# A change to a kernel

A Trainium2 kernel in raw Bass. Each change is traced through the code before it is run; then its result is given, and at the end why.

## The inputs

The reference program's inputs, by name, type and shape:

~~~text
x: float32 [4, 512, 512]
ctx_1024: float32 [4, 1601, 256]
pos_1xS: int32 [1, 512]
mask_BxS_ik0: int32 [4, 512]
L0_xattn_W_mem: float32 [512, 256]
L0_xattn_W_gate: float32 [512, 1024]
L0_xattn_b_gate: float32 [512]
L0_xattn_norm_w: float32 [512]
L1_xattn_ln_in_w: float32 [512]
L1_xattn_ln_post_attn_w: float32 [512]
L1_xattn_ln_post_cross_w: float32 [512]
L1_xattn_v_qkv: float32 [512, 1536]
L1_xattn_l_qkv: float32 [512, 1536]
L1_xattn_v_dense: float32 [512, 512]
L1_xattn_l_dense: float32 [512, 512]
L1_xattn_cq_w: float32 [512, 256]
L1_xattn_ckv_w: float32 [256, 512]
L1_xattn_cdense_w: float32 [256, 512]
L1_xattn_v_gate: float32 [512, 1376]
L1_xattn_v_up: float32 [512, 1376]
L1_xattn_v_down: float32 [1376, 512]
L1_xattn_l_gate: float32 [512, 1376]
L1_xattn_l_up: float32 [512, 1376]
L1_xattn_l_down: float32 [1376, 512]
~~~

## The kernel

This version passes the check below. Parts that the changes do not touch are left out, as marked.

~~~python
import concourse.bass as bass
from concourse import mybir
from contextlib import ExitStack
B, S, D = 4, 512, 512
KEYS, E = 1601, 256
P = 128
DT, ET, ST = D // P, E // P, S // P
KT = -(-KEYS // P)
KEY_TILES = [(i * P, min(P, KEYS - i * P)) for i in range(KT)]
KEY_BANKS = [(i * S, min(S, KEYS - i * S)) for i in range(-(-KEYS // S))]
KPAD = KEYS + KEYS % 2
NH, HD, CHD = 16, 32, 16
# ... lines 13 to 18 left out
def program(nc, t, out):
# ... lines 20 to 24 left out
    ones_d = scratch("ones_rows", [NH // 2, KPAD])
    k_heads_d = scratch("cross_k_by_part", [B, 2, ET * P, KPAD])
    q_heads_d = scratch("cross_q_by_part", [B, 2, ET * P, S])
    sums_d, shift_d = scratch("sums_by_head", [2, 4, S]), scratch("shift_by_head", [2, 4 * ST, P])
    inverse_d = scratch("inverse_sums", [2, P, NH // 4 * ST])
    v_heads_d = scratch("cross_v_by_group", [B, NH // 4, P, KT, 4, CHD + 1])
    w12_d = scratch("w_mem_gate", [E, D])
    h_d = scratch("stream_after_attention", [B, P, DT, S])
    qs_d, ks_d = scratch("self_q_by_part", [B, 2, D, S]), scratch("self_k_by_part", [B, 2, D, S])
    vs_d = scratch("self_v_by_group", [B, NH // 4, P, ST, P])
    att_d = scratch("self_rows_by_batch", [B, P, NH // 4, S])
    gated_d = scratch("stream_after_gate", [B, P, DT, S])
    early_d = scratch("early_v_by_batch", [B, 1, 1], i32)
    keep_d = scratch("keep_expert_by_token", [2, B, S])
    with ExitStack() as keep:
# ... lines 40 to 63 left out
        def stage(names):
            ctx = ExitStack()
            sems = [ctx.enter_context(nc.semaphore(n)) for n in names.split()]
            return ctx, sems
        ctx, sems = stage("s_one s_const s_st s_pos s_hot s_tab s_w s_ms s_wm s_w12 s_w12c")
        s_one, s_const, s_st, s_pos, s_hot, s_tab, s_w, s_ms, s_wm, s_w12, s_w12c = sems
        with ctx:
# ... lines 71 to 79 left out
            with nc.Block() as block:
                @block.sync
                def _(sp):
# ... lines 83 to 89 left out
                    sp.wait_ge(s_one, 1)
                    sp.dma_start(ones_d, ones_big[:, :]).then_inc(s_st, 16)
# ... lines 92 to 103 left out
                def _(dve):
# ... lines 105 to 108 left out
                    nc.vector.memset(ones_big[:, :], 1.0).then_inc(s_one, 1)
# ... lines 110 to 112 left out
                    nc.vector.tensor_scalar(wrap[:, :], posf[:, :], 0.0, float(S), ALU.is_lt, ALU.mult).then_inc(s_hot, 1)
# ... lines 114 to 120 left out
                    nc.vector.tensor_scalar(neg_ident[:, :], ident[:, :], -1.0, None, ALU.mult)
# ... lines 122 to 128 left out
                    nc.vector.tensor_tensor(out=w_both[:, :], in0=cols[:, 0, :], in1=cols[:, 1, :], op=ALU.mult)
# ... lines 130 to 155 left out
        def split_w(dve, n, s_loaded, s_high, s_split, s_used, rows=P, width=512):
            raw, hi, lo = (x[0:rows, n % k, 0:width] for x, k in ((w_raw, RAW), (w_hi, SPLIT), (w_lo, SPLIT)))
            dve.wait_ge(s_loaded[n % RAW], 16 * (n // RAW + 1))
            if n >= SPLIT:
                dve.wait_ge(s_used, n - SPLIT + 1)
# ... lines 161 to 175 left out
        def memory_attention(b, early, cn, xh, xl, early_v):
            NB = len(KEY_BANKS)
            NU = DT + ET * NB
# ... lines 179 to 187 left out
            with ctx:
# ... lines 189 to 194 left out
                shift = sb("shift", [P, ST, P], f32r, ctx=ctx)
# ... lines 196 to 204 left out
                with nc.Block() as block:
# ... lines 206 to 248 left out
                    def _(dve):
# ... lines 250 to 261 left out
                        for q in range(ST):
# ... lines 263 to 267 left out
                            nc.vector.tensor_scalar(shift[:, q, :], neg_ident[:, :], row_max[:, q:q + 1], None,
                                                    ALU.mult).then_inc(s["s_dg"], 1)
# ... lines 270 to 273 left out
                        nc.vector.tensor_tensor(out=keep_expert[:, 1, 0:S - 1], in0=one[:, 0:S - 1], in1=one[:, 1:S],
                                                op=ALU.mult).then_inc(s["s_k"], 1)
                        dve.wait_ge(s["s_k"], 3)
                        nc.vector.tensor_scalar(keep_expert[:, 0, :], keep_expert[:, 1, :], -1.0, 1.0, ALU.mult, ALU.add)
# ... lines 278 to 284 left out
                        nc.vector.reciprocal(rq[:, :], ps[:, 7, 0:ST]).then_inc(s["s_cn"], 1)
# ... lines 286 to 289 left out
                        for e in range(ET):
                            nc.vector.tensor_tensor(out=tmp[:, e, :], in0=unscaled[:, e, :], in1=ps[:, 6, :], op=ALU.mult)\
# ... lines 292 to 302 left out
                    def _(pe):
# ... lines 304 to 326 left out
                        def scores(kt):
# ... lines 328 to 331 left out
                            nc.tensor.matmul(bank, ones_r[:, 0:kn], shift[:, :, :].rearrange("p a n -> p (a n)"),
# ... lines 333 to 371 left out
        class Norm:
# ... lines 373 to 404 left out
            def apply(self, dve):
                s, rs, outs, full = self.s, self.rs, self.outs, self.full
                dve.wait_ge(s["s_ex"], 1)
                if self.NS == 2:
                    nc.vector.tensor_tensor(out=self.sums2[:, :], in0=rs[0], in1=rs[0], op=ALU.mult).then_inc(s["s_rs"], 1)
                    dve.wait_ge(s["s_ss"], 2)
                    dve.wait_ge(s["s_rs"], 1)
                    nc.vector.tensor_tensor(out=self.sums2[:, :], in0=self.sums2[:, :], in1=ps[:, self.bank + 1, :],
                                            op=ALU.mult).then_inc(s["s_rs"], 1)
                    for k in range(DT):
                        nc.vector.scalar_tensor_tensor(out=h[:, k, :], in0=h[:, k, :], scalar=cols[:, 0, k:k + 1],
                                                       in1=rs[0], op0=ALU.mult, op1=ALU.mult).then_inc(s["s_nh"], 1)
# ... lines 417 to 419 left out
                if len(outs) == 2:
                    for e in range(2):
                        nc.vector.tensor_tensor(out=self.kept[:, e, :], in0=rs[-1], in1=keep_expert[:, e, :],
                                                op=ALU.mult).then_inc(s["s_kp"], 1)
# ... lines 424 to 426 left out
                for n in range(len(tiles) + 1):
                    if n < len(tiles):
# ... lines 429 to 431 left out
                        nc.vector.scalar_tensor_tensor(out=full[:, n % 2, :], in0=h[:, k, :],
                                                       scalar=cols[:, self.w, k:k + 1], in1=by[e],
                                                       op0=ALU.mult, op1=ALU.mult).then_inc(s["s_n"], 1)
# ... lines 435 to 440 left out
        STACK = 3 * HD
        def gate_qkv(b, early, cn, early_v):
            names = ("s_c s_b s_eg s_g s_x s_xh s_xl s_sq s_sum s_ss s_rs s_tab s_h s_qf s_rot s_t1 s_rp s_rh s_rl s_rc s_rcc "
                     "s_vn s_up " + WSEMS)
# ... lines 445 to 453 left out
            with ctx:
# ... lines 455 to 465 left out
                with nc.Block() as block:
                    @block.sync
                    def _(sp):
                        for n in range(3 * G):
                            g, e, k = n // G, n % G // DT, n % DT
                            load_w(sp, n, weights[e][k * P:(k + 1) * P, g * D:(g + 1) * D], wl, s["s_ws"])
                            if n == RAW - 1:
                                sp.dma_start(keep_d[:, b, :].rearrange("e (a n) -> a e n", a=1), keep_expert[0:1, :, :])\
                                    .then_inc(s["s_up"], 16)
                                sp.dma_start(early_d[b], early_v[:, :]).then_inc(s["s_up"], 16)
                        sp.wait_ge(s["s_h"], DT)
                        sp.dma_start(gated_d[b], h[:, :, :]).then_inc(s["s_up"], 16)
                        for c in range(2 * DT):
                            dst, k = qs_d if c < DT else ks_d, c % DT
                            for part, rows, ready in ((0, hi, "s_rh"), (1, lo, "s_rl")):
                                sp.wait_ge(s[ready], c + 1)
                                sp.dma_start(dst[b, part, k * P:(k + 1) * P, :], rows[c].bitcast(f32)).then_inc(s["s_up"], 16)
                        sp.wait_ge(s["s_vn"], ST)
                        for g in range(NH // 4):
                            sp.dma_start(vs_d[b, g], v_nat[:, :, g * P:(g + 1) * P]).then_inc(s["s_up"], 16)
                        sp.wait_ge(s["s_up"], 16 * (3 + 4 * DT + NH // 4))
# ... lines 487 to 523 left out
                    def _(pool):
# ... lines 525 to 531 left out
                        for c in range(2 * DT):
# ... lines 533 to 537 left out
                            nc.gpsimd.tensor_tensor(out=t1[:, c % 2, :], in0=plain[:, c, :], in1=cos_r, op=ALU.mult)\
                                .then_inc(s["s_t1"], 1)
                    @block.vector
                    def _(dve):
# ... lines 542 to 548 left out
                        def fuse(j):
                            dve.wait_ge(s["s_eg"], j + 1)
                            dve.wait_ge(s["s_b"], j + 1)
                            nc.vector.tensor_tensor(out=eg[:, j, :], in0=eg[:, j, :], in1=ps[:, MC_BANKS[j], :], op=ALU.mult)\
# ... lines 553 to 556 left out
                        def mask_x(n):
# ... lines 558 to 562 left out
                            nc.vector.scalar_tensor_tensor(out=full[:, n % 2, :], in0=h[:, k, :], scalar=w_both[:, k:k + 1],
                                                           in1=keep_expert[:, e, :], op0=ALU.mult, op1=ALU.mult).then_inc(s["s_x"], 1)
# ... lines 565 to 569 left out
                        def second_sums():
                            dve.wait_ge(s["s_rs"], 2)
                            nc.vector.tensor_tensor(out=rs1[:, :], in0=rs0[:, :], in1=rs0[:, :], op=ALU.mult).then_inc(s["s_tab"], 1)
                            dve.wait_ge(s["s_ss"], 2)
                            dve.wait_ge(s["s_tab"], 1)
                            nc.vector.tensor_tensor(out=rs1[:, :], in0=rs1[:, :], in1=ps[:, bank[1], :], op=ALU.mult)\
                                .then_inc(s["s_tab"], 1)
                        def tables():
                            dve.wait_ge(s["s_rs"], 4)
                            nc.vector.tensor_tensor(out=rs1[:, :], in0=rs1[:, :], in1=rs0[:, :], op=ALU.mult).then_inc(s["s_tab"], 1)
                            dve.wait_ge(s["s_tab"], 3)
                            nc.vector.tensor_tensor(out=cos_r, in0=cos_t[:, :], in1=rs1[:, :], op=ALU.mult).then_inc(s["s_tab"], 1)
                            nc.vector.tensor_tensor(out=sin_r, in0=sin_t[:, :], in1=rs1[:, :], op=ALU.mult).then_inc(s["s_tab"], 1)
# ... lines 583 to 607 left out
                        for k in range(DT):
                            nc.vector.scalar_tensor_tensor(out=h[:, k, :], in0=h[:, k, :], scalar=cols[:, 0, k:k + 1],
                                                           in1=rs0[:, :], op0=ALU.mult, op1=ALU.mult).then_inc(s["s_h"], 1)
                        for n in range(2 * G, 2 * G + 2):
                            split(n)
                        for c in range(2 * DT + 1):
                            if c < 2 * DT:
# ... lines 615 to 617 left out
                                nc.vector.tensor_tensor(out=t2[:, c % 2, :], in0=ps[:, GATE_BANKS[c % 4], :], in1=sin_r,
                                                        op=ALU.mult).then_inc(s["s_rp"], 1)
# ... lines 620 to 700 left out
                                project(n, t0)
                        for_v_tokens(early_v, run)
                clear(sems)
        def self_side_work(groups, steps, maxima, lead):
            feed = [("max", 0, i) for i in range(maxima)] + [("turn", 0)]
            for g in range(1, groups):
                units = [("max", g, i) for i in range(maxima)]
                feed += units[:2] + [("turn", g - 1)] * (g > 1) + units[2:]
            feed.append(("turn", groups - 1))
            first = maxima + 1 + lead
            start, feed, given, by_step = feed[:first], feed[first:], 0, []
            for v in range(groups * steps):
                g, i = divmod(v, steps)
                now = [("flip", g - 1)] if g and i == 8 else []
                due = -(-(v + 1) * (maxima + 1) // steps)
                while feed and given < due:
# ... lines 717 to 728 stand in the diff
            GB, SCALE = NH // 4, float(HD) ** -0.5
            NG = B * GB
            max_units = [(0, 0, 4), (1, 0, 2), (1, 2, 2)] + [(q, j, 1) for q in (2, 3) for j in range(4)]
            score_units = [(kt, j, 1) for kt in (0, 1) for j in range(4)] + [(2, 0, 2), (2, 2, 2), (3, 0, 4)]
            NU = len(score_units)
            ends = {i: kt for i, (kt, j, n) in enumerate(score_units) if j + n == 4}
            start, by_step = self_side_work(NG, NU, len(max_units), 8)
            order = start + [o for now in by_step for o in now]
            banked = [o for o in order if o[0] in ("max", "turn")]
            place = {o: n for n, o in enumerate(banked)}
            VALUES, SUMS, SCORES = 3, 4, 5
            with ctx:
                k_r, q_r = sb("k_ring", [P, RING * 4, S], f32r, ctx=ctx), sb("q_ring", [P, RING * 4, S], f32r, ctx=ctx)
                v_r = sb("v_ring", [P, RING, ST, P], ctx=ctx)
                row_max = sb("row_max_s", [P, 2, 4, ST], ctx=ctx)
                shift = sb("shift_s", [4 * ST, 2, P], f32r, ctx=ctx)
                pT = sb("pT_s", [P, 3, 4, S], ctx=ctx)
                osb, att = sb("osb_s", [P, 2, 2, S], ctx=ctx), sb("att_s", [P, 2, S], ctx=ctx)
                sums, rq = sb("sums_s", [P, 4 * ST], ctx=ctx), sb("rq_s", [P, 4 * ST], ctx=ctx)
                rq_rows = sb("rq_rows_s", [P, S], ctx=ctx)
                def heads_of(bank, n, width):
                    return bank[:, 0:n * width].rearrange("p (j k) -> p j k", j=n)
# ... lines 751 to 759 stand in the diff
                            for ring, src, parts in ((q_r, qs_d, (0, 0, 1)), (k_r, ks_d, (0, 1, 0))):
# ... lines 761 to 778 stand in the diff
                            pool.wait_ge(s["s_ro"], 16 * (2 * g + 1))
                            if g:
                                pool.wait_ge(s["s_rq"], g)
                            pool.dma_start(sums[:, :], sums_d[g % 2].rearrange("j (c n) -> (j c) n", n=4 * ST)).then_inc(s["s_rs"], 16)
                        def scale_rows(g):
                            pool.wait_ge(s["s_rq"], g + 1)
                            pool.dma_start(inverse_d[g % 2], rq[:, :]).then_inc(s["s_ro"], 16)
                            pool.wait_ge(s["s_ro"], 16 * (2 * g + 2))
                            if g:
                                pool.wait_ge(s["s_at"], g)
                            for j in range(4):
                                pool.dma_start(rq_rows[j * HD:(j + 1) * HD, :],
                                               inverse_d[g % 2, j * HD:(j + 1) * HD, :].rearrange("(o c) n -> o (c n)", o=1)
                                               .broadcast_to((HD, S))).then_inc(s["s_rb"], 16)
                            pool.wait_ge(s["s_rb"], 64 * (g + 1))
                            if g >= 2:
                                pool.wait_ge(s["s_up"], 16 * (g - 1))
                            nc.gpsimd.tensor_tensor(out=att[:, g % 2, :], in0=osb[:, g % 2, 0, :], in1=rq_rows[:, :], op=ALU.mult)\
# ... lines 797 to 813 stand in the diff
                            act.wait_ge(s["s_pv"], ST * (g + 1))
                            if g >= 2:
                                act.wait_ge(s["s_at"], g - 1)
                            nc.scalar.activation(osb[:, g % 2, :, :], ps[:, VALUES:SUMS + 1, :], ACT.Copy).then_inc(s["s_ob"], 1)
                        for v in range(NG * NU):
                            g, i = divmod(v, NU)
                            kt, j, n = score_units[i]
                            u, width = g * ST + kt, S - kt * P
                            act.wait_ge(s["s_sc"], v + 1)
                            if u >= 3 and j == 0:
                                act.wait_ge(s["s_pv"], u - 2)
                            nc.scalar.activation(pT[:, u % 3, j:j + n, 0:width], heads_of(ps[:, SCORES + v % 3, :], n, width),
                                                 ACT.Exp, scale=SCALE).then_inc(s["s_exp"], 1)
                            if g and i == 2:
                                keep_sums(g - 1)
                        keep_sums(NG - 1)
                    @block.vector
                    def _(dve):
                        for o in order:
                            g = o[1]
                            if o[0] == "flip":
                                dve.wait_ge(s["s_rs"], 16 * (g + 1))
                                if g:
                                    dve.wait_ge(s["s_ro"], 32 * g)
                                nc.vector.reciprocal(rq[:, :], sums[:, :]).then_inc(s["s_rq"], 1)
                            else:
                                n = place[o]
                                bank = ps[:, n % 3, :]
                                if o[0] == "turn" and g >= 2:
                                    dve.wait_ge(s["s_so"], 16 * (g - 1))
                                dve.wait_ge(s["s_fill"], n + 1)
                                if o[0] == "max":
                                    q, j, heads = max_units[o[2]]
                                    nc.vector.tensor_reduce(out=row_max[:, g % 2, j:j + heads, q],
                                                            in_=heads_of(bank, heads, (q + 1) * P), axis=AX.X, op=ALU.max)\
# ... lines 849 to 854 stand in the diff
                            if o not in place:
                                return
                            n, g = place[o], o[1]
                            bank = ps[:, n % 3, :]
                            if n >= 3:
                                pe.wait_ge(s["s_used"], n - 2)
                            if o[0] == "max":
                                q, j, heads = max_units[o[2]]
                                width, cut, at = (q + 1) * P, slice(q * P, (q + 1) * P), 4 * (g % RING) + j
                                if o[2] == 0:
                                    pe.wait_ge(s_kq[g % RING], 16 * KQ_LOADS * (g // RING + 1))
                                nc.tensor.matmul(heads_of(bank, heads, width)[:, :, cut], ident_b[:, :], mask_qk[:, 0:heads, :],
                                                 start=True, stop=False, skip_group_check=True)
                                for m in range(heads):
                                    last = nc.tensor.matmul(bank[:, m * width:(m + 1) * width], q_r[0:STACK, at + m, cut],
                                                            k_r[0:STACK, at + m, 0:width], start=False, stop=m == heads - 1,
                                                            skip_group_check=True)
                            else:
                                pe.wait_ge(s["s_used"], place["max", g, len(max_units) - 1] + 1)
# ... lines 874 to 877 left out
                        def scores(v):
# ... lines 879 to 882 left out
                            if v == 0:
                                pe.wait_ge(s["s_one"], 16)
                            if i == 0:
                                pe.wait_ge(s["s_sh"], 16 * (g + 1))
# ... lines 887 to 890 left out
                            for m in range(heads):
                                last = nc.tensor.matmul(bank[:, m * width:(m + 1) * width], k_r[0:STACK + 1, at + m, cut],
                                                        q_r[0:STACK + 1, at + m, kt * P:S], start=False, stop=m == heads - 1,
                                                        skip_group_check=True)
                            last.then_inc(s["s_sc"], 1)
                        def values(v):
# ... lines 897 to 902 left out
                            if kt == 0:
                                pe.wait_ge(s_vr[g % RING], 16 * (g // RING + 1))
                                if g:
                                    pe.wait_ge(s["s_ob"], g)
                            for m in range(4):
                                nc.tensor.matmul(ps[m * HD:(m + 1) * HD, VALUES, kt * P:S],
                                                 v_r[:, g % RING, kt, m * HD:(m + 1) * HD], pT[:, u % 3, m, 0:width],
# ... lines 910 to 918 left out
                        for v in range(NG * NU):
                            todo = [o for o in by_step[v] if o in place]
# ... lines 921 to 930 left out
        def add_projection(b, tiles, early_v):
# ... lines 932 to 936 left out
            with ctx:
                att, own = sb("att_in", [P, DT, S], ctx=ctx), sb("own", [P, 2, 2, S], ctx=ctx)
                ah, al = (sb(f"att_{n}", [P, 2, DT, S], f32r, ctx=ctx) for n in ("h", "l"))
                with nc.Block() as block:
                    @block.sync
                    def _(sp):
                        for k in range(DT):
                            sp.dma_start(att[:, k, :], att_d[b, :, k, :]).then_inc(s["s_att"], 16)
# ... lines 945 to 968 left out
                    def _(dve):
                        def mask_rows(n):
# ... lines 971 to 975 left out
                            nc.vector.tensor_tensor(out=own[:, k % 2, e, :], in0=att[:, k, :], in1=keep_expert[:, e, :],
                                                    op=ALU.mult).then_inc(s["s_own"], 1)
# ... lines 978 to 1001 left out
        def cross_projections(b):
            names = "s_c s_th s_tl s_k s_h s_l s_v s_vc s_q s_qh s_ql s_up s_ms " + NORM_SEMS + WSEMS
# ... lines 1004 to 1006 left out
            NB, RING = len(KEY_BANKS), 7
# ... lines 1008 to 1011 left out
            with ctx:
# ... lines 1013 to 1019 left out
                with nc.Block() as block:
                    @block.sync
                    def _(sp):
# ... lines 1023 to 1028 left out
                        sp.dma_start(h_d[b], h[:, :, :]).then_inc(s["s_up"], 16)
                        sp.wait_ge(s["s_vc"], KT)
                        for g in range(NH // 4):
                            sp.dma_start(v_heads_d[b, g], v_aug[:, :, 4 * g:4 * g + 4, :]).then_inc(s["s_up"], 16)
                        for o, i in made[KT:]:
                            if o == "k":
                                c, (k0, kn) = i // NB, KEY_BANKS[i % NB]
                                kn += kn % 2
                                for part, src, ready in ((0, hi, "s_h"), (1, lo, "s_l")):
                                    sp.wait_ge(s[ready], i + 1)
                                    sp.dma_start(k_heads_d[b, part, c * P:(c + 1) * P, k0:k0 + kn],
                                                 src[:, c, k0:k0 + kn].bitcast(f32)).then_inc(s["s_up"], 16)
                            else:
                                for part, src, ready in ((0, q_hi, "s_qh"), (1, q_lo, "s_ql")):
                                    sp.wait_ge(s[ready], i + 1)
                                    sp.dma_start(q_heads_d[b, part, i * P:(i + 1) * P, :], src[:, i, :].bitcast(f32))\
                                        .then_inc(s["s_up"], 16)
                        sp.wait_ge(s["s_up"], 16 * (1 + NH // 4 + 2 * ET * NB + 2 * ET))
# ... lines 1047 to 1139 left out
        def cross_side_work(groups, steps, maxima, lead):
            feed = [("max", 0, i) for i in range(maxima)] + [("turn", 0)]
            for g in range(1, groups):
                units = [("max", g, i) for i in range(maxima)]
                feed += units[:2] + [("turn", g - 1)] * (g > 1) + units[2:]
            feed.append(("turn", groups - 1))
            first = maxima + 1 + lead
            start, feed, given, by_step = feed[:first], feed[first:], 0, []
            for u in range(groups * steps):
                g, kt = divmod(u, steps)
                now = []
                if g and kt == 7:
                    now.append(("flip", g - 1))
                due = -(-(u + 1) * (maxima + 1) // steps)
                while feed and given < due:
                    now.append(feed.pop(0))
                    given += 1
                by_step.append(now)
            early = [("dense", b, j) for b in range(groups // 4 - 1) for j in range(4)]
            by_step.append([("flip", groups - 1)] + early + [("dense", groups // 4 - 1, j) for j in range(4)])
            return start, by_step
        def cross_attention(h_all):
            RING, KQ_LOADS = 3, 12
            names = ("s_zero s_kq0 s_kq1 s_kq2 s_v0 s_v1 s_v2 s_one s_cw s_ch s_cl s_hin s_fill s_used s_rm s_sh s_sc s_exp "
                     "s_pv s_ob s_rs s_rq s_so s_ro s_rb s_at s_ac s_high s_low")
            ctx, sems = stage(names)
            s = dict(zip(names.split(), sems))
            s_kq, s_vr = ([s[f"{n}{i}"] for i in range(RING)] for n in ("s_kq", "s_v"))
            GB, SCALE = NH // 4, float(CHD) ** -0.5
            NG = B * GB
            PAIRS, QUARTERS = 2, len(MAX_STARTS)
            UNITS = PAIRS * ST * QUARTERS
            start, by_step = cross_side_work(NG, KT, UNITS, 12)
            order = start + [o for now in by_step for o in now]
            banked = [o for o in order if o[0] in ("max", "turn", "dense")]
            place = {o: n for n, o in enumerate(banked)}
            with ctx:
                k_r = sb("kx_ring", [P, RING, 2, KPAD], f32r, ctx=ctx)
                q_r = sb("qx_ring", [P, RING, 2, S], f32r, ctx=ctx)
                v_r = sb("vx_ring", [P, RING, KT, 4, CHD + 1], ctx=ctx)
# ... lines 1180 to 1182 left out
                shift = sb("shift_x", [4 * ST, 2, P], ctx=ctx, dt=f32r)
                pT = sb("pT_x", [P, 3, 4, S], ctx=ctx)
                osb, att = sb("osb_x", [P, 2, S], ctx=ctx), sb("att_x", [P, S], ctx=ctx)
                sums, rq = sb("sums_x", [P, 4 * ST], ctx=ctx), sb("rq_x", [P, 4 * ST], ctx=ctx)
                rq_rows = sb("rq_rows", [P, S], ctx=ctx)
                pairs = sb("att_pairs", [P, 2, S], ctx=ctx)
                ah, al = sb("cross_h", [P, NG // 2, S], f32r, ctx=ctx), sb("cross_l", [P, NG // 2, S], f32r, ctx=ctx)
                with nc.Block() as block:
                    @block.sync
                    def _(sp):
                        def load_keys(g):
                            b, i, r0 = g // GB, g % RING, g % GB * 4 * CHD
                            if g >= RING:
                                sp.wait_ge(s["s_sc"], 4 * KT * (g - RING + 1))
                            else:
                                sp.wait_ge(s["s_zero"], 2 * (g + 1))
                            for ring, src in ((q_r, q_heads_d), (k_r, k_heads_d)):
                                for par in range(2):
                                    for r in range(3):
                                        rows = slice(par * STEP + r * CHD, par * STEP + (r + 1) * CHD)
                                        part = src[b, (r // 2 if ring is q_r else r % 2), r0:r0 + 4 * CHD, :]
                                        heads = part.rearrange("(a two r) n -> two r a n", two=2, r=CHD)
                                        sp.dma_start(ring[rows, i, :, :].bitcast(f32), heads[par]).then_inc(s_kq[i], 16)
                        def load_values(g):
                            if g >= RING:
                                sp.wait_ge(s["s_pv"], KT * (g - RING + 1))
                            sp.dma_start(v_r[:, g % RING, :, :, :], v_heads_d[g // GB, g % GB]).then_inc(s_vr[g % RING], 16)
                        load_keys(0)
                        load_keys(1)
                        load_values(0)
                        sp.dma_start(cd[:, 0:ET, :], t["L1_xattn_cdense_w"].rearrange("(a p) n -> p a n", p=P)).then_inc(s["s_cw"], 16)
                        load_values(1)
                        sp.wait_ge(s["s_zero"], 2 * RING)
                        for par in range(2):
                            row = par * STEP + SHIFT
                            sp.dma_start(k_r[row:row + 1, :, :, :].bitcast(f32).rearrange("o i a n -> o (i a) n"),
                                         ones_d[0:2 * RING].rearrange("(o h) n -> o h n", o=1)).then_inc(s["s_one"], 16)
                        for g in range(2, NG):
                            load_keys(g)
                            load_values(g)
                            sp.dma_start(h_all[:, (g - 2) // DT, (g - 2) % DT, :], h_d[(g - 2) // DT, :, (g - 2) % DT, :])\
                                .then_inc(s["s_hin"], 16)
                        for k in range(NG - 2, B * DT):
                            sp.dma_start(h_all[:, k // DT, k % DT, :], h_d[k // DT, :, k % DT, :]).then_inc(s["s_hin"], 16)
                        sp.wait_ge(s["s_hin"], 16 * B * DT)
                    @block.gpsimd
                    def _(pool):
                        def shifts(g):
                            pool.wait_ge(s["s_used"], place["turn", g] + 1)
                            pool.dma_start(shift_d[g % 2], shift[:, g % 2, :].bitcast(f32)).then_inc(s["s_so"], 16)
                            pool.wait_ge(s["s_so"], 16 * (g + 1))
                            heads = shift_d[g % 2].rearrange("(a two q) n -> two a (q n)", two=2, q=ST)
                            pool.dma_start(q_r[SHIFT:P:STEP, g % RING, :, :].bitcast(f32), heads).then_inc(s["s_sh"], 16)
                        def scale_rows(g):
                            pool.wait_ge(s["s_ob"], g + 1)
                            if g:
                                pool.wait_ge(s["s_rq"], g)
                            pool.dma_start(sums_d[g % 2], osb[CHD:P:HD, g % 2, :]).then_inc(s["s_ro"], 16)
                            pool.wait_ge(s["s_ro"], 16 * (2 * g + 1))
                            pool.dma_start(sums[:, :], sums_d[g % 2].rearrange("j (c n) -> (j c) n", n=4 * ST)).then_inc(s["s_rs"], 16)
                            pool.wait_ge(s["s_rq"], g + 1)
                            pool.dma_start(inverse_d[g % 2], rq[:, :]).then_inc(s["s_ro"], 16)
                            pool.wait_ge(s["s_ro"], 16 * (2 * g + 2))
                            if g:
                                pool.wait_ge(s["s_at"], g)
                            for j in range(4):
                                pool.dma_start(rq_rows[j * HD:(j + 1) * HD, :],
                                               inverse_d[g % 2, j * HD:(j + 1) * HD, :].rearrange("(o c) n -> o (c n)", o=1)
                                               .broadcast_to((HD, S))).then_inc(s["s_rb"], 16)
                        def pack(g):
                            pool.wait_ge(s["s_rb"], 64 * (g + 1))
                            if g:
                                pool.wait_ge(s["s_ac"], 64 * g)
                            nc.gpsimd.tensor_tensor(out=att[:, :], in0=osb[:, g % 2, :], in1=rq_rows[:, :], op=ALU.mult)\
                                .then_inc(s["s_at"], 1)
                            pool.wait_ge(s["s_at"], g + 1)
                            if g >= 4 and g % 2 == 0:
                                pool.wait_ge(s["s_low"], g // 2 - 1)
                            for j in range(4):
                                row = g % 2 * 4 * CHD + j * CHD
                                pool.dma_start(pairs[row:row + CHD, g // 2 % 2, :], att[j * HD:j * HD + CHD, :])\
# ... lines 1264 to 1268 left out
                        shifts(0)
                        for g in range(NG):
                            if g:
                                scale_rows(g - 1)
                            if g + 1 < NG:
                                shifts(g + 1)
# ... lines 1275 to 1278 left out
                        scale_rows(NG - 1)
# ... lines 1280 to 1282 left out
                    def _(act):
                        def keep_sums(g):
                            act.wait_ge(s["s_pv"], KT * (g + 1))
                            if g >= 2:
                                act.wait_ge(s["s_at"], g - 1)
                            nc.scalar.activation(osb[:, g % 2, :], ps[:, 4, :], ACT.Copy).then_inc(s["s_ob"], 1)
# ... lines 1289 to 1311 left out
                    def _(dve):
                        for i in range(RING):
                            nc.vector.memset(q_r[:, i, :, :].bitcast(f32), 0.0).then_inc(s["s_zero"], 1)
                            nc.vector.memset(k_r[:, i, :, :].bitcast(f32), 0.0).then_inc(s["s_zero"], 1)
                        for o in order:
# ... lines 1317 to 1322 left out
                            if o[0] == "flip":
# ... lines 1324 to 1327 left out
                                nc.vector.reciprocal(rq[:, :], sums[:, :]).then_inc(s["s_rq"], 1)
                            else:
                                n, g = place[o], o[1]
                                at = 2 * (n % 2)
                                if o[0] == "turn" and g >= 2:
                                    dve.wait_ge(s["s_so"], 16 * (g - 1))
                                dve.wait_ge(s["s_fill"], n + 1)
                                if o[0] == "max":
                                    pair, quarter, q = o[2] % PAIRS, o[2] // PAIRS % QUARTERS, o[2] // (PAIRS * QUARTERS)
                                    nc.vector.tensor_reduce(out=quarters[:, g % 2, pair, :, q, quarter],
                                                            in_=ps[:, at:at + 2, 0:MAXW], axis=AX.X, op=ALU.max)\
                                        .then_inc(s["s_used"], 1)
                                elif o[0] == "turn":
                                    nc.vector.tensor_copy(shift[:, g % 2, :], ps[0:4 * ST, at, 0:P]).then_inc(s["s_used"], 1)
                                else:
                                    b, j = o[1], o[2]
                                    dve.wait_ge(s["s_hin"], 16 * B * DT)
                                    nc.vector.tensor_tensor(out=h_all[:, b, j, :], in0=h_all[:, b, j, :], in1=ps[:, at, :],
                                                            op=ALU.add).then_inc(s["s_used"], 1)
                                if o[0] == "max" and o[2] == UNITS - 1:
                                    dve.wait_ge(s["s_used"], n + 1)
# ... lines 1349 to 1353 left out
                    def _(pe):
                        def fill(o):
                            if o not in place:
                                return
                            n, g = place[o], o[1]
                            at = 2 * (n % 2)
                            if n >= 2:
                                pe.wait_ge(s["s_used"], n - 1)
                            if o[0] == "max":
# ... lines 1363 to 1366 left out
                                for par in range(2):
                                    rows = slice(par * STEP, par * STEP + SHIFT)
                                    last = nc.tensor.matmul(ps[:, at + par, 0:MAXW], q_r[rows, g % RING, pair, q * P:(q + 1) * P],
                                                            k_r[rows, g % RING, pair, k0:k0 + MAXW], start=True, stop=True)
                            elif o[0] == "turn":
# ... lines 1372 to 1383 left out
                        def scores(u, pair):
                            g, kt = divmod(u, KT)
                            k0, kn = KEY_TILES[kt]
                            if kt == 0 and pair == 0:
                                pe.wait_ge(s["s_one"], 32)
                                pe.wait_ge(s["s_sh"], 16 * (g + 1))
# ... lines 1390 to 1392 left out
                            for par in range(2):
                                rows = slice(par * STEP, par * STEP + SHIFT + 1)
                                nc.tensor.matmul(ps[0:kn, 5 + (v + par) % 3, :], k_r[rows, g % RING, pair, k0:k0 + kn],
                                                 q_r[rows, g % RING, pair, :], start=True, stop=True).then_inc(s["s_sc"], 1)
                        def values(u, part):
                            g, kt = divmod(u, KT)
                            kn = KEY_TILES[kt][1]
                            if part == 0:
                                pe.wait_ge(s["s_exp"], 4 * u + 4)
                                if kt == 0:
                                    pe.wait_ge(s_vr[g % RING], 16 * (g // RING + 1))
                                if kt == 0 and g:
                                    pe.wait_ge(s["s_ob"], g)
                            queries = slice(part * S // 2, (part + 1) * S // 2)
                            for j in range(4):
                                last = nc.tensor.matmul(ps[j * HD:j * HD + CHD + 1, 4, queries], v_r[0:kn, g % RING, kt, j, :],
# ... lines 1409 to 1416 left out
                        for u in range(NG * KT):
                            todo = [o for o in by_step[u] if o in place]
# ... lines 1419 to 1432 left out
                        for o in by_step[NG * KT]:
                            fill(o)
                clear(sems)
        def feed_forward(expert, groups, h_all, x_hi, x_lo, keep_all, flags=None):
# ... lines 1437 to 1441 left out
            NC, NG = len(HID_TILES), len(groups)
# ... lines 1443 to 1446 left out
            for c in range(ALL):
                tiles.append(("d", c))
                if c + 2 < ALL:
                    tiles += [("g", c + 2), ("u", c + 2)]
            place = {o: n for n, o in enumerate(tiles)}
            def rows(i):
                return slice(groups[i] * P, (groups[i] + 1) * P)
            def by_batch(tile):
                return tile.rearrange("p (b n) -> p b n", n=P)
            with ctx:
# ... lines 1457 to 1461 left out
                with nc.Block() as block:
                    @block.sync
                    def _(sp):
# ... lines 1465 to 1468 left out
                        for n, (w, c) in enumerate(tiles):
# ... lines 1470 to 1475 left out
                            if n == RAW - 1 and normed:
                                for e in range(2):
                                    sp.dma_start(keep_all[:, e, :, :], keep_d[e:e + 1].broadcast_to((P, B, S)))\
# ... lines 1479 to 1484 left out
                    def _(act):
# ... lines 1486 to 1493 left out
                        def round_x(i, k):
                            act.wait_ge(s["s_nx"], DT * i + k + 1)
                            nc.scalar.activation(x_hi[:, groups[i], k, :], full[:, k % 2, :], ACT.Copy).then_inc(s["s_nhi"], 1)
# ... lines 1497 to 1502 left out
                        for c in range(ALL):
                            i, cn = c // NC, HID_TILES[c % NC][1]
                            act.wait_ge(s["s_wu"], place["g", c] + 1)
# ... lines 1506 to 1509 left out
                            if c >= 2:
                                act.wait_ge(s["s_wu"], place["d", c - 2] + 1)
# ... lines 1512 to 1521 left out
                    def _(pool):
                        for c in range(ALL):
# ... lines 1524 to 1527 left out
                            nc.gpsimd.tensor_tensor(out=by_batch(sg[0:cn, c % 2, :]), in0=by_batch(sg[0:cn, c % 2, :]),
                                                    in1=keep_all[0:cn, expert, :, rows(i)], op=ALU.mult).then_inc(s["s_kp"], 1)
# ... lines 1530 to 1537 left out
                    def _(dve):
                        def split_tile(w, c):
                            cn = HID_TILES[c % NC][1]
                            rows_, width = (cn, D) if w == "d" else (P, DT * cn)
                            split_w(dve, place[w, c], wl, s["s_wh"], s["s_ws"], s["s_wu"], rows_, width)
# ... lines 1543 to 1545 left out
                        def scale_x(i, k):
# ... lines 1547 to 1550 left out
                            nc.vector.scalar_tensor_tensor(out=by_batch(full[:, k % 2, :]), in0=h_all[:, :, k, rows(i)],
                                                           scalar=cols[:, 3, k:k + 1], in1=by_batch(rs[:, :]),
                                                           op0=ALU.mult, op1=ALU.mult).then_inc(s["s_nx"], 1)
                        def rest_x(i, k):
                            dve.wait_ge(s["s_nhi"], DT * i + k + 1)
                            nc.vector.tensor_tensor(out=x_lo[:, groups[i], k, :], in0=full[:, k % 2, :],
                                                    in1=x_hi[:, groups[i], k, :].bitcast(f32), op=ALU.subtract)\
# ... lines 1558 to 1576 left out
                        for c in range(ALL):
# ... lines 1578 to 1582 left out
                            dve.wait_ge(s["s_wu"], place["u", c] + 1)
                            nc.vector.tensor_tensor(out=prod[0:cn, c % 2, :], in0=ps[0:cn, 6 + c % 2, :], in1=sg[0:cn, c % 2, :],
                                                    op=ALU.mult).then_inc(s["s_mu"], 1)
# ... lines 1586 to 1589 left out
                            if c % NC == 0 and c or c == ALL - 1:
                                last = c // NC - 1 if c < ALL - 1 else NG - 1
                                dve.wait_ge(s["s_wu"], place["d", NC * last + NC - 1] + 1)
# ... lines 1593 to 1603 left out
                    def _(pe):
# ... lines 1605 to 1609 left out
                        for n, (w, c) in enumerate(tiles):
# ... lines 1611 to 1629 left out
                            else:
# ... lines 1631 to 1637 left out
                                for k in range(DT):
                                    cut = slice(k * cn, (k + 1) * cn)
                                    last = three(bank, w_hi[:, slot, cut], w_lo[:, slot, cut], x_hi[:, groups[i], k, :],
# ... lines 1641 to 1712 left out
~~~

## The check

Each version is built for the chip and then run in the instruction-level simulator with its race detector on. The run must end, and the outputs must be finite and agree with the reference within bounds. A version can fail by a data race, a semaphore race, a deadlock, NaN or inf, wrong values, a read of memory that it has not written, or a refusal by the build. The simulator fills memory that was never written with NaN and refuses most reads of bytes that still belong to an earlier tile. The race detector takes semaphore waits and drains, with what follows from them, as order. Queue order serves between TensorE's matmuls and transposes, except in the row-tile case below; on another engine it does not order a compute instruction's write after an earlier compute instruction's read, whatever the distance. It also counts as data races, when nothing orders them, two engines on one PSUM bank and 32-partition quadrant, reads included; two matmuls from different row tiles of one tiling mode into one bank and quadrant; and two Pool instructions in which different Q7 cores both read or both write the same 16 partitions, the cores being counted from each operand's start partition. A wait on an engine's compute instruction covers its earlier compute instructions. Most reads of SBUF or PSUM bytes last written under another tensor's name are refused, padding included.

## Change 1, to the kernel above

~~~diff
--- before.py
+++ after.py
@@ -717,12 +717,12 @@
                     now.append(feed.pop(0))
                     given += 1
                 by_step.append(now)
-            by_step.append([("flip", groups - 1)])
+            by_step.append([])
             return start, by_step
         def self_attention():
             RING, KQ_LOADS = 4, 6
             names = ("s_kq0 s_kq1 s_kq2 s_kq3 s_v0 s_v1 s_v2 s_v3 s_one s_fill s_used s_so s_sh s_sc s_exp s_pv s_ob s_ro s_rs "
-                     "s_rq s_rb s_at s_up")
+                     "s_rq s_rb s_at s_up s_last")
             ctx, sems = stage(names)
             s = dict(zip(names.split(), sems))
             s_kq, s_vr = ([s[f"{n}{i}"] for i in range(RING)] for n in ("s_kq", "s_v"))
@@ -751,9 +751,7 @@
                 with nc.Block() as block:
                     @block.sync
                     def _(sp):
-                        sp.dma_start(k_r[STACK:STACK + 1, :, :].bitcast(f32).rearrange("a (r h) n -> a r (h n)", r=8),
-                                     ones_d[:, 0:RING * 4 // 8 * S].rearrange("(a r) n -> a r n", a=1)).then_inc(s["s_one"], 16)
-                        for g in range(NG):
+                        def load_keys(g):
                             b, i, rows = g // GB, g % RING, slice(g % GB * P, (g % GB + 1) * P)
                             if g >= RING:
                                 sp.wait_ge(s["s_sc"], NU * (g - RING + 1))
@@ -761,18 +759,36 @@
                                 for r, part in enumerate(parts):
                                     sp.dma_start(ring[r * HD:(r + 1) * HD, 4 * i:4 * i + 4, :].bitcast(f32),
                                                  src[b, part, rows, :].rearrange("(j d) n -> d j n", d=HD)).then_inc(s_kq[i], 16)
+                        def load_values(g):
                             if g >= RING:
                                 sp.wait_ge(s["s_pv"], ST * (g - RING + 1))
-                            sp.dma_start(v_r[:, i, :, :], vs_d[b, g % GB]).then_inc(s_vr[i], 16)
+                            sp.dma_start(v_r[:, g % RING, :, :], vs_d[g // GB, g % GB]).then_inc(s_vr[g % RING], 16)
+                        def shifts(g):
+                            sp.wait_ge(s["s_used"], place["turn", g] + 1)
+                            sp.dma_start(shift_d[g % 2], shift[:, g % 2, :].bitcast(f32)).then_inc(s["s_so"], 16)
+                            sp.wait_ge(s["s_so"], 16 * (g + 1))
+                            i = g % RING
+                            sp.dma_start(q_r[STACK:STACK + 1, 4 * i:4 * i + 4, :].bitcast(f32),
+                                         shift_d[g % 2].rearrange("(o j q) n -> o j (q n)", o=1, q=ST)).then_inc(s["s_sh"], 16)
+                        load_keys(0)
+                        load_keys(1)
+                        sp.dma_start(k_r[STACK:STACK + 1, :, :].bitcast(f32).rearrange("a (r h) n -> a r (h n)", r=8),
+                                     ones_d[:, 0:RING * 4 // 8 * S].rearrange("(a r) n -> a r n", a=1)).then_inc(s["s_one"], 16)
+                        load_values(0)
+                        shifts(0)
+                        load_values(1)
+                        load_keys(2)
+                        load_values(2)
+                        for g in range(1, NG):
+                            if g + 2 < NG:
+                                load_keys(g + 2)
+                                load_values(g + 2)
+                            shifts(g)
+                        sp.wait_ge(s["s_last"], 2)
+                        sp.dma_start(att_d[B - 1, :, GB - 1, :], att[:, (NG - 1) % 2, :]).then_inc(s["s_up"], 16)
+                        sp.wait_ge(s["s_up"], 16 * NG)
                     @block.gpsimd
                     def _(pool):
-                        def shifts(g):
-                            pool.wait_ge(s["s_used"], place["turn", g] + 1)
-                            pool.dma_start(shift_d[g % 2], shift[:, g % 2, :].bitcast(f32)).then_inc(s["s_so"], 16)
-                            pool.wait_ge(s["s_so"], 16 * (g + 1))
-                            i = g % RING
-                            pool.dma_start(q_r[STACK:STACK + 1, 4 * i:4 * i + 4, :].bitcast(f32),
-                                           shift_d[g % 2].rearrange("(o j q) n -> o j (q n)", o=1, q=ST)).then_inc(s["s_sh"], 16)
                         def spread_sums(g):
                             pool.wait_ge(s["s_ob"], g + 1)
                             pool.dma_start(sums_d[g % 2], osb[0:P:HD, g % 2, 1, :]).then_inc(s["s_ro"], 16)
@@ -797,17 +813,9 @@
                                 .then_inc(s["s_at"], 1)
                             pool.wait_ge(s["s_at"], g + 1)
                             pool.dma_start(att_d[g // GB, :, g % GB, :], att[:, g % 2, :]).then_inc(s["s_up"], 16)
-                        shifts(0)
-                        for g in range(NG):
-                            if g:
-                                spread_sums(g - 1)
-                            if g + 1 < NG:
-                                shifts(g + 1)
-                            if g:
-                                scale_rows(g - 1)
-                        spread_sums(NG - 1)
-                        scale_rows(NG - 1)
-                        pool.wait_ge(s["s_up"], 16 * NG)
+                        for g in range(NG - 1):
+                            spread_sums(g)
+                            scale_rows(g)
                     @block.scalar
                     def _(act):
                         def keep_sums(g):
@@ -849,6 +857,14 @@
                                         .then_inc(s["s_used"], 1)
                                 else:
                                     nc.vector.tensor_copy(shift[:, g % 2, :], bank[0:4 * ST, 0:P]).then_inc(s["s_used"], 1)
+                        g = NG - 1
+                        dve.wait_ge(s["s_ob"], NG)
+                        dve.wait_ge(s["s_at"], g)
+                        nc.vector.reciprocal(rq_rows[:, :], osb[:, g % 2, 1, :]).then_inc(s["s_last"], 1)
+                        dve.wait_ge(s["s_last"], 1)
+                        dve.wait_ge(s["s_up"], 16 * (g - 1))
+                        nc.vector.tensor_tensor(out=att[:, g % 2, :], in0=osb[:, g % 2, 0, :], in1=rq_rows[:, :], op=ALU.mult)\
+                            .then_inc(s["s_last"], 1)
                     @block.tensor
                     def _(pe):
                         def fill(o):
~~~

### Trace

1. The diff, in order.
 - `by_step.append([])`: drops `("flip", 15)` from the DVE order.
 - `s_last` is a new semaphore.
 - Sync: `load_keys`, `load_values` and `shifts` become functions. The ones load moves after `load_keys(1)`. `shifts` moves here from Pool (`shift_d`, `q_r` row 96, `s_so`, `s_sh`). A last store of `att[:, 1, :]` to `att_d[3, :, 3, :]` is added, and the `s_up` wait of 256 moves here.
 - Pool: `shifts` is gone, and `spread_sums`/`scale_rows` run for g = 0..14 only.
 - DVE tail: reciprocal of `osb[:, 1, 1, :]` into `rq_rows`, product into `att[:, 1, :]`, with waits on `s_ob`, `s_at`, `s_last`, `s_up`.

2. The schedule. NG = 16, NU = 11, and `max_units` has 3 + 8 = 11 entries, so `first` = 20. `start` = max0 (11), turn 0, max1 units 0..7. Then `due` = ceil(12(v+1)/11). The feed continues with max1 8..10, max2 0..1, turn 1 as the sixth item. Turn 1 is therefore given at v = 4, turn 2 (18th) at v = 15, and turn g at step 4 of group g-1. Flips 0..14 come at i = 8 of groups 1..15. Only flip 15 is gone, and Pool's loop of 0..14 asks for exactly 15 `s_rq` increments. These counts agree.

3. Does each load and shift still happen once? Keys and values 0, 1, 2 are explicit, and `g + 2` for g = 1..13 gives 3..15. Shifts are 0, then 1..15. The `s_kq`, `s_vr`, `s_so` and `s_sh` totals are unchanged.

4. Can Sync block before a shift that its own wait needs? At startup `shifts(0)` waits for `s_used` >= 12. That needs max0 and turn 0, so keys 0. The PE's following start items need keys 1. Both were issued earlier. Then values 1, keys 2, values 2, keys 3, values 3 carry no ring wait, and `shifts(1)` waits for turn 1, which follows max2 0..1: keys 2 are issued.
 Middle trip g = 7: `load_keys(9)` waits `s_sc` >= 11*6 = 66, the scores of groups 0..5. `load_values(9)` waits `s_pv` >= 4*6 = 24, the values of groups 0..5. Scores of group 6 need `shifts(6)`, issued on the previous trip. Do the values of group 5 need scores of group 7? ACT's exp of tile u = 27 (group 6, kt 3) waits `s_pv` >= 25, so the PE must deliver 24 before group 6 can finish. No cycle appears there. Turn 7 comes in group 6 after max8 0..1, whose keys were issued on trip 6. In group 7, max9 needs keys 9, issued before `shifts(7)`.
 Last trips: g = 14 and 15 do only shifts, needing turns 14 and 15. Turn 15 is the last feed item and is given during group 14 or at the latest within `by_step`; it has no later keys in front of it. Closed.

5. Did Pool's removed shifts order anything else? `q_r` row 96 of slot g % 4 was read by scores of group g-4. `shifts(g)` waits on the DVE copy of turn g, which waits `s_fill` from a PE instruction issued in group g-1. The Trainium skill's PSUM page states that matmuls start and complete in program order, so the older reads are over. `shift_d[g % 2]`: the load of g-2 raises `s_sh`, awaited by scores of group g-2, which come before turn g on PE. The DVE's rewrite of `shift` at turn g waits `s_so` >= 16(g-1), covering store g-2. None of these chains rests on the issuing engine. Sync also waits `s_so` between the DRAM write and the read of it.

6. The ones load writes `k_r` row 96 across all slots, while key loads write rows 0..95. PE waits `s_one` 16 at v = 0. Disjoint, and still ordered.

7. Pool without shifts. Trip g: wait `s_ob` g+1, store sums, `s_ro` 16(2g+1), `s_rq` g, load sums; the flip gives `s_rq` g+1; store inverse, `s_ro` 32(g+1); `s_at` g; four broadcasts; `s_rb` 64(g+1). `keep_sums(k)` on ACT runs at i = 2 of group k+1 and needs `s_at` >= k-1, that is group k-2, whose flip is at i = 8 of group k-1. That is earlier. For g = 14 the flip is at v = 173 and `keep_sums(14)` at v = 167. No hang.

8. DVE tail, inputs. `s_ob` >= 16 covers `keep_sums(15)`, which wrote both halves of `osb` slot 1. That ACT copy waits `s_at` >= 14, and PE's values need no DVE step beyond `order`, so the DVE is not waiting on itself. `s_at` >= 15 covers Pool's product 14, the last reader of `rq_rows`; Pool had waited `s_rb` 960 before it, so the broadcast writes are in too. The tail's read of `rq_rows` after its own write has `s_last` >= 1 between. All operands are f32 SBUF tiles of 128 x 512 at partition 0, legal for DVE.

9. Are the sums present on all 128 partitions? Formerly only rows 0, 32, 64, 96 of `osb[..., 1, :]` were used, the inverse then being spread over 32 rows. The matmul into bank SUMS is in the lines left out. What is printed: values go to `ps[m * HD:(m + 1) * HD, VALUES, ...]`, and ACT copies all 128 partitions of both banks. A stationary operand of 32 equal columns would put the same sum on all 32 rows; a single column would leave 31 rows foreign. A full-height copy of SUMS fits the first, but the deciding line is not shown. This remains a residual risk.

10. `att` slot 1 rewrite. Its last store is group 13's, the fourteenth, and the wait is `s_up` >= 16*14 = 224. Could store 14, also issued, fill the count? The Trainium skill's DMA page warns that two DMAs in flight on one semaphore can do this. Before the change Pool waited for the same 224 after issuing store 14 on the same queue. The DVE's wait demands the same count of the same stores and may even come before store 14 is issued. By then `s_at` 15 proves at least 208 through Pool's own earlier wait, so any hazard is no wider than before. Store 13 was also issued a whole group earlier.

11. Do Sync's increments on `s_up` mix with those waits? Sync's store follows `s_last` >= 2, which follows the DVE's 224 wait and, through `s_at` 15, Pool's last wait on `s_up` (208). So Sync's 16 cannot meet either wait. The final wait of 256 needs all 15 Pool stores and this one, before `clear(sems)`. `s_last` ends at 2, awaited.

12. Last store address: g = 15 gives batch 3, group 3, slot 1, equal to `att_d[B - 1, :, GB - 1, :]`. Arithmetic is one over the sum times the value, as before.

13. Weighing: no cycle, lost load or unordered access was found. The riskiest new access is the DVE write of `att[:, 1, :]`, closed by `dve.wait_ge(s["s_up"], 16 * (g - 1))` to the extent the former Pool wait closed it. Next is the read of all 128 rows of sums, which rests on an unseen matmul. The forecast is a pass, with wrong values or a race as the smaller possibilities.

Verdict before the run: it passes the check (chance of passing: 86 in 100).

### Result

The version failed with a semaphore race.

~~~text
SemaphoreRace: SP (I-2292) increments semaphore 188:s_up from 240 to 256 and is not ordered after Pool (I-5386)'s wait for it >= 240, which can be met by Pool (I-2561) (incremented it to 240) and also by this update: on hardware the wait may pass after either.
~~~

## Trying a fix

The message sets Sync's only increment of `s_up`, the store to `att_d[B - 1, :, GB - 1, :]` (240 to 256), against a Pool wait for 240. Pool's printed waits end at `16 * (g - 1)` = 208 for g = 14, as step 11 counts. The wait for 240 equals Pool's 15 stores times 16, so it is likely made where the Block ends or in left-out lines. I-2561 is Pool's fifteenth store. The DVE tail waits for only 16 * 14 = 224, so `s_last` reaches 2, and Sync's store goes out, while that fifteenth store may be in flight. The added Sync store set this off. The increment must follow the counted ones. A tail wait for 16 * g = 240 passes that order on through `s_last`, and covers both stores in step 10's doubt.

~~~diff
--- before.py
+++ after.py
@@ -863,5 +863,5 @@
                         nc.vector.reciprocal(rq_rows[:, :], osb[:, g % 2, 1, :]).then_inc(s["s_last"], 1)
                         dve.wait_ge(s["s_last"], 1)
-                        dve.wait_ge(s["s_up"], 16 * (g - 1))
+                        dve.wait_ge(s["s_up"], 16 * g)
                         nc.vector.tensor_tensor(out=att[:, g % 2, :], in0=osb[:, g % 2, 0, :], in1=rq_rows[:, :], op=ALU.mult)\
                             .then_inc(s["s_last"], 1)
~~~

With g = 15 the DVE waits for 240, which Pool's 15 stores alone can supply, since Sync's store comes after the tail. Sync's increment is then ordered after all that the Pool wait counts. No cycle arises: Pool's last store needs nothing from the tail. Semaphore totals and space stay as they were. What remains is a fault the first one hid, chiefly the unseen matmul that must place sums on all 128 rows. A pass is likely. Chance of passing: 86 in 100.

The patched version stopped with an error in the simulator.

~~~text
RuntimeError: Attempt to update semaphore #188 s_up but it's being used by a software dma
~~~

### A second try, on top of the first

The run shows that the first patch fell short. The message is no longer the order race, but a refusal to let semaphore 188, `s_up`, be updated while a software DMA uses it. Pool's 15 stores to `att_d` in `scale_rows` go out on GpSimd, whose DMAs are software-generated, and raise `s_up` by 16 each. The sixteenth store was moved to Sync, whose DMAs are hardware-generated, and raises the same semaphore. Order alone cannot cure that sharing. The other moved increments, `s_so` and `s_sh`, went to Sync whole, while `s_ro`, `s_rs` and `s_rb` stayed with Pool, so `s_up` is the only mixed one printed in this stage. The Sync store needs a semaphore of its own, and the closing wait has to split: 16 * 15 = 240 for Pool, 16 for Sync.

~~~diff
--- before.py
+++ after.py
@@ -723,5 +723,5 @@
             RING, KQ_LOADS = 4, 6
             names = ("s_kq0 s_kq1 s_kq2 s_kq3 s_v0 s_v1 s_v2 s_v3 s_one s_fill s_used s_so s_sh s_sc s_exp s_pv s_ob s_ro s_rs "
-                     "s_rq s_rb s_at s_up s_last")
+                     "s_rq s_rb s_at s_up s_last s_end")
             ctx, sems = stage(names)
             s = dict(zip(names.split(), sems))
@@ -786,6 +786,7 @@
                             shifts(g)
                         sp.wait_ge(s["s_last"], 2)
-                        sp.dma_start(att_d[B - 1, :, GB - 1, :], att[:, (NG - 1) % 2, :]).then_inc(s["s_up"], 16)
-                        sp.wait_ge(s["s_up"], 16 * NG)
+                        sp.dma_start(att_d[B - 1, :, GB - 1, :], att[:, (NG - 1) % 2, :]).then_inc(s["s_end"], 16)
+                        sp.wait_ge(s["s_up"], 16 * (NG - 1))
+                        sp.wait_ge(s["s_end"], 16)
                     @block.gpsimd
                     def _(pool):
~~~

`s_up` is now raised by Pool's stores alone and ends at 240, which the DVE tail and Sync both await. `s_end` is raised once, by Sync, and awaited at 16 before `clear(sems)`. The stage holds one semaphore more, 25 by its names, against 29 in `cross_attention`, so the count should fit. No wait asks for more than is given. The remaining risk is a hidden fault behind the stop, chiefly the sums on all 128 rows; a pass is likely. Chance of passing: 88 in 100.

The patched version passed the check.

The run confirms the patched version in the simulator; it was not run on a chip. `s_end` cures the sharing and keeps the whole change. Whether `s_end` passes with the old tail wait of `16 * (g - 1)` was not run. The `16 * g` kept from the first try makes the product also wait for group 14's store, which closes step 10's doubt for the tail. The first try's "must follow the counted ones" is too strict: an increment ordered after the wait would be safe as well. Where the wait for 240 is made stayed a guess.

## Why change 1 failed

The race message gives the first rule: a wait must not be satisfiable by an update ordered neither after it nor after the increments that it counted. Nothing ordered Sync's store after Pool's store of group 14.

The simulator's refusal in the second run gives another rule: a semaphore in use by a software DMA takes no update from outside. Sync's DMA is a hardware one, so ordering it later could not save the shared `s_up`. It needed its own semaphore.

Before the change only Pool raised `s_up`, on one software path, and it ended with `pool.wait_ge(s["s_up"], 16 * NG)`. The check, which that version passed, found neither rule broken there.

Harm on a chip from the race is unclear: in the failing version Sync's wait for 256 still covers every store, and what follows I-5386 is not printed.

The trace in hindsight. Step 11 stopped short: "So Sync's 16 cannot meet either wait" holds for the printed 208 and 224, the only waits it tested. It did not ask whether Sync's increment was ordered against Pool's store 14, nor whether a software and a hardware DMA may raise one semaphore. Step 1 recorded the final wait as moved, but no step followed Pool out of the block. The printed waits showed the gap: `dve.wait_ge(s["s_at"], g)` can be met before store 14 is issued.

Step 10 closed the 224 wait on the old code's same habit. With two DMAs in flight on one semaphore, the Trainium skill's DMA page says such a count can pass early. No message reports it. The patched version settles the doubt for the DVE tail by waiting for 240.

Step 2 is slightly off: turn 15 is item 172 of the feed left after `start`, given at v = 156, step 2 of group 14. Nothing depends on it.

To carry over. When one DMA of a series moves to another engine but keeps the semaphore, check, for each wait that does not count its increment, that the increment is ordered after the wait or after the increments that the wait counts, and that the first engine's last DMAs are still awaited. If the move crosses from software to hardware DMAs, order is not enough: give the moved DMA its own semaphore.
